# A change to a kernel

A Trainium2 kernel in raw Bass. Each change is traced through the code before it is run; then its result is given, and at the end why.

## The inputs

From the reference program:

~~~python
kernel_name = 'mk_adaln_ffn_d1_seqx_r8_919c57'
~~~

The reference program's inputs, by name, type and shape:

~~~text
x: float32 [16, 128, 128]
fside_Bx1x1024x16_0: float32 [16, 1, 128, 16]
cond_1024: float32 [16, 128]
L0_cond_W: float32 [128, 128]
L0_cond_fc_bias: float32 [128]
L0_ffn_gate_w: float32 [16, 128]
L0_ffn_up_w: float32 [16, 512, 128]
L0_ffn_up_b: float32 [16, 512]
L0_ffn_gw: float32 [16, 512, 128]
L0_ffn_gb: float32 [16, 512]
L0_ffn_down_w: float32 [16, 128, 512]
L0_ffn_down_b: float32 [16, 128]
L0_ffn_sh_gate_w: float32 [256, 128]
L0_ffn_sh_up_w: float32 [256, 128]
L0_ffn_sh_down_w: float32 [128, 256]
~~~

## The kernel

This version passes the check below.

~~~python
from contextlib import ExitStack
import concourse.bass as bass
from concourse import mybir
ALU = mybir.AluOpType
ACT = mybir.ActivationFunctionType
AX_X = mybir.AxisListType.X
F32 = mybir.dt.float32
BF16 = mybir.dt.bfloat16
I32 = mybir.dt.int32
P = 128
B = 16
T = B * P
R = 16
E = 16
CAP = T * 2 // E
CT = CAP // P
F = 512
FC = F // P
SH = 256
SC = SH // P
K = P // E
CH = T // K
HB = CH // P
ROW = P + E
UPPER = [4.0 ** (6 - n) for n in range(7)]
LOWER = [4.0 ** (7 - n) / 65536 for n in range(8)]
STEPS = len(UPPER) + len(LOWER)
C_WT, C_COND, C_FCB = 0, 128, 144
C_FIRST = C_FCB + 1
C_GATE, C_ID, C_J, C_UNIT = C_FIRST, C_FIRST + 240, C_FIRST + 368, C_FIRST + 369
C_NEXT = C_UNIT + 3 * STEPS
C_N = C_NEXT + 3 * STEPS
WARM = 8
IN_STEPS, OUT_STEPS = range(0, 14), range(2, STEPS)
SLOTS = B - len(OUT_STEPS)
GATE_AT = P - E
B_ONES, B_HALF, B_LOW, B_IOTA = 0, P, 2 * P, 3 * P
B_BLK = B_IOTA + P * B
B_N = B_BLK + E * B
S_G, S_U, S_D = 0, SH, 2 * SH
S_N = 3 * SH
G_G, G_U, G_GB, G_UB = 0, F, 2 * F, 2 * F + FC
G_N = 2 * F + 2 * FC
def moe_program(nc, xT, fsT, cf, cb, shw, wgu, wd, down_b, out):
    ctx = ExitStack()
    with ctx:
        def sb(name, shape, dt=F32):
            return ctx.enter_context(nc.sbuf_tensor(name, shape, dt))
        def sem(name):
            return ctx.enter_context(nc.semaphore(name))
        table = nc.dram_tensor("h_and_scores", (T, ROW), F32, kind="Internal").ap()
        xT_sb = sb("xT_sb", [P, B, P])
        fsT_sb = sb("fsT_sb", [R, B, P])
        cf_sb = sb("cf_sb", [P, C_N])
        cb_sb = sb("cb_sb", [P, B_N], BF16)
        sh_sb = sb("sh_sb", [P, S_N])
        db_sb = sb("db_sb", [P, E, P])
        wgu_sb = [sb(f"wgu{i}", [P, G_N]) for i in range(2)]
        wd_sb = [sb(f"wd{i}", [P, FC, P]) for i in range(2)]
        biasT = sb("biasT", [P, B])
        weff = sb("weff", [P, B, P])
        hT = sb("hT", [P, T])
        hrow = sb("hrow", [P, B, ROW])
        score = sb("score", [P, CH])
        cand = sb("cand", [P, 3])
        place = sb("place", [P, 1])
        place4 = sb("place4", [P, 1])
        passed = sb("passed", [P, 3])
        coarse = sb("coarse", [P, CH], mybir.dt.uint16)
        fine = sb("fine", [P, CH])
        signs = sb("signs", [P, CH])
        low_half = sb("low_half", [P, CH])
        hits = sb("hits", [P, 2, CH], BF16)
        cnt = sb("cnt", [P, 3], BF16)
        warm = sb("warm", [P, P], BF16)
        spare = sb("spare", [P, 2])
        rank_cnt = sb("rank_cnt", [P, 3], BF16)
        above = sb("above", [P, CH])
        equal = sb("equal", [P, CH])
        zeros = sb("zeros", [P, CH])
        ranks = sb("ranks", [P, 2, CH])
        slot = sb("slot", [P, CH])
        second = sb("second", [P, E, B])
        row_of = sb("row_of", [P, E, B], BF16)
        parts = sb("parts", [P, 2, E, B], BF16)
        sh_silu = [sb(f"sh_silu{i}", [P, SH]) for i in range(2)]
        sh_up = [sb(f"sh_up{i}", [P, SH]) for i in range(2)]
        sh_act = [sb(f"sh_act{i}", [P, SH]) for i in range(2)]
        first = sb("first", [P, B, P])
        onehot = [sb(f"onehot{i}", [P, P, B], BF16) for i in range(2)]
        parts_of = [sb(f"parts_of{i}", [P, CT, 4, B], BF16) for i in range(2)]
        idx_all = sb("idx_all", [P, E, CT], I32)
        idx_g = [sb(f"idx_g{i}", [P, CT], I32) for i in range(2)]
        idx_s = [sb(f"idx_s{i}", [P, CT], I32) for i in range(2)]
        rows = [sb(f"rows{i}", [P, CT, ROW]) for i in range(2)]
        weight = sb("weight", [P, E, CT])
        xinT = [sb(f"xinT{i}", [P, CAP]) for i in range(2)]
        silu = sb("silu", [P, FC, CAP])
        act_sb = [sb(f"act{i}", [P, FC, CAP]) for i in range(2)]
        y_raw = sb("y_raw", [P, CT, P])
        y_sb = [sb(f"y{i}", [P, CT, P]) for i in range(2)]
        bank = [ctx.enter_context(nc.psum_tensor(f"bank{i}", [P, 512], F32)) for i in range(8)]
        WT = cf_sb[:, C_WT:C_WT + P]
        ident = cf_sb[:, C_ID:C_ID + P]
        token = cf_sb[:, C_J:C_J + 1]
        ones = cb_sb[:, B_ONES:B_ONES + P]
        half = cb_sb[:, B_HALF:B_HALF + P]
        halves = score[:].bitcast(mybir.dt.uint16).rearrange("p (c two) -> p c two", two=2)
        lower = cb_sb[:, B_LOW:B_LOW + P]
        iota = cb_sb[:, B_IOTA:B_IOTA + P * B].rearrange("p (m b) -> p m b", b=B)
        block_at = cb_sb[:, B_BLK:B_BLK + E * B].rearrange("p (e b) -> p e b", b=B)
        ld_fs, ld_wt, ld_cf, ld_cb, warm_ready = (
            sem("ld_fs"), sem("ld_wt"), sem("ld_cf"), sem("ld_cb"), sem("warm_ready"))
        ld_x = [sem(f"ld_x{g}") for g in range(4)]
        ld_sh, ld_db = sem("ld_sh"), sem("ld_db")
        ld_wgu = [sem(f"ld_wgu{i}") for i in range(2)]
        ld_wd = [sem(f"ld_wd{i}") for i in range(2)]
        bias_ready, lowrank_ready, weff_ready = sem("bias_ready"), sem("lowrank_ready"), sem("weff_ready")
        y_ready, h_ready, hrow_T, hrow_ready = sem("y_ready"), sem("h_ready"), sem("hrow_T"), sem("hrow_ready")
        logits_ready, score_ready, scoreT, hscore_ready = (
            sem("logits_ready"), sem("score_ready"), sem("scoreT"), sem("hscore_ready"))
        counted, counted_act, summed, cand_ready, fine_ready, low_ready, coarse_ready = (
            sem("counted"), sem("counted_act"), sem("summed"), sem("cand_ready"), sem("fine_ready"), sem("low_ready"),
            sem("coarse_ready"))
        sh_gu, sh_up_ready, sh_act_ready, sh_down, first_ready = (
            sem("sh_gu"), sem("sh_up_ready"), sem("sh_act_ready"), sem("sh_down"), sem("first_ready"))
        rank_counted, offs_ready, slot_ready, slotT, chain = (
            sem("rank_counted"), sem("offs_ready"), sem("slot_ready"), sem("slotT"), sem("chain"))
        parts_ready, pool_turn, second_ready = sem("parts_ready"), sem("pool_turn"), sem("second_ready")
        table_done = [sem(f"table_done{i}") for i in range(2)]
        first_done = [sem(f"first_done{i}") for i in range(2)]
        onehot_ready, idx_summed, idx_ready = sem("onehot_ready"), sem("idx_summed"), sem("idx_ready")
        gathered = [sem(f"gathered{i}") for i in range(2)]
        scattered = [sem(f"scattered{i}") for i in range(2)]
        xin_T, xin_ready = sem("xin_T"), sem("xin_ready")
        gu_ready, silu_ready, act_ready = sem("gu_ready"), sem("silu_ready"), sem("act_ready")
        down_ready, y_read, y_done = sem("down_ready"), sem("y_read"), sem("y_done")
        def loads(s, e):
            return e // 2 * s + s
        UNROLL = 4
        TURNS = (E - 4) // UNROLL
        sh_bank = [bank[1], bank[7]]
        def shared_behind(n, finish, start):
            if n in OUT_STEPS:
                finish(OUT_STEPS.index(n))
            if n in IN_STEPS:
                start(IN_STEPS.index(n))
        def shared_slot(n, finish, start):
            if len(OUT_STEPS) + n < B:
                finish(len(OUT_STEPS) + n)
            if len(IN_STEPS) + n < B:
                start(len(IN_STEPS) + n)
        block = ctx.enter_context(nc.Block())
        @block.sync
        def _(sp):
            sp.dma_start(fsT_sb[:], fsT).then_inc(ld_fs, 16)
            for g in range(4):
                sp.dma_start(xT_sb[:, 4 * g:4 * g + 4, :], xT[:, 4 * g:4 * g + 4, :]).then_inc(ld_x[g], 16)
            sp.dma_start(cf_sb[:, C_FIRST:], cf[:, C_FIRST:]).then_inc(ld_cf, 16)
            sp.dma_start(cb_sb[:], cb).then_inc(ld_cb, 16)
            sp.dma_start(sh_sb[:], shw).then_inc(ld_sh, 16)
            for e in range(2):
                sp.dma_start(wgu_sb[e][:], wgu[e]).then_inc(ld_wgu[e], 16)
                sp.dma_start(wd_sb[e][:], wd[e]).then_inc(ld_wd[e], 16)
            sp.dma_start(db_sb[:], down_b.partition_broadcast(P)).then_inc(ld_db, 16)
            sp.wait_ge(hrow_ready, 4)
            sp.wait_ge(hscore_ready, 1)
            trows = table.rearrange("(b p) c -> p b c", p=P)
            for n in range(2):
                sp.dma_start(trows[:, 8 * n:8 * n + 8, :], hrow[:, 8 * n:8 * n + 8, :]).then_inc(table_done[n], 16)
            orows = out.rearrange("b p c -> p b c")
            for n in range(2):
                sp.wait_ge(first_ready, 8 * n + 8)
                sp.dma_start(orows[:, 8 * n:8 * n + 8, :], first[:, 8 * n:8 * n + 8, :]).then_inc(first_done[n], 16)
            def load_gu(e, p):
                sp.wait_ge(act_ready, e * FC - FC)
                sp.dma_start(wgu_sb[p][:], wgu[bass.ds(e, 1)].rearrange("o p c -> (o p) c")).then_inc(ld_wgu[p], 16)
            def load_d(e, p):
                sp.wait_ge(down_ready, e - 1)
                sp.dma_start(wd_sb[p][:], wd[bass.ds(e, 1)].rearrange("o p c d -> (o p) c d")).then_inc(ld_wd[p], 16)
            with sp.Fori(0, (E - 2) // 2) as i:
                for u in range(2):
                    load_gu(i * 2 + (2 + u), u)
                    load_d(i * 2 + (2 + u), u)
            for s in scattered:
                sp.wait_ge(s, 16 * CT * E // 2)
        @block.tensor
        def _(pe):
            def keep_warm(n, to=bank[7]):
                for _ in range(n):
                    pe.matmul(to[:, :], nc.const_aps.tensor(1.0, [P, P], BF16),
                              nc.const_aps.tensor(1.0, [P, 512], BF16), start=True, stop=True)
            keep_warm(WARM)
            def low_rank(g):
                for n in range(4):
                    f = fsT_sb[:, 4 * g + n, :]
                    mm = pe.matmul(bank[g][:, n * P:(n + 1) * P], f, f, start=True, stop=True)
                mm.then_inc(lowrank_ready, 1)
                keep_warm(1)
            def project(g):
                pe.wait_ge(weff_ready, g + 1)
                pe.wait_ge(ld_x[g], 16)
                for n in range(4):
                    mm = pe.matmul(bank[4 + g][:, n * P:(n + 1) * P], weff[:, 4 * g + n, :],
                                   xT_sb[:, 4 * g + n, :], start=True, stop=True)
                mm.then_inc(y_ready, 1)
            def logits(g):
                for k in range(g * 4 // HB, (g + 1) * 4 // HB):
                    pe.wait_ge(h_ready, max(HB * (k + 1), 4))
                    at = C_GATE + GATE_AT - E * k
                    mm = pe.matmul(bank[4][:, 0:CH], cf_sb[:, at:at + P], hT[:, k * CH:(k + 1) * CH],
                                   start=(k == 0), stop=(k == K - 1))
                if g == 3:
                    mm.then_inc(logits_ready, 1)
            def h_rows(g):
                for b in range(4 * g, 4 * g + 4):
                    tr = pe.transpose(bank[g][:, b % 4 * P:(b % 4 + 1) * P], hT[:, b * P:(b + 1) * P], ident)
                tr.then_inc(hrow_T, 1)
            pe.wait_ge(ld_fs, 16)
            low_rank(0)
            low_rank(1)
            project(0)
            low_rank(2)
            project(1)
            low_rank(3)
            project(2)
            pe.wait_ge(ld_cf, 16)
            logits(0)
            project(3)
            h_rows(0)
            logits(1)
            h_rows(1)
            logits(2)
            logits(3)
            h_rows(2)
            h_rows(3)
            def shared_in(t):
                if t > 1:
                    pe.wait_ge(sh_up_ready, t - 1)
                for c in range(2 * SC):
                    mm = pe.matmul(sh_bank[t % 2][:, c * P:(c + 1) * P], sh_sb[:, c * P:(c + 1) * P],
                                   hT[:, t * P:(t + 1) * P], start=True, stop=True)
                mm.then_inc(sh_gu, 1)
            def shared_out(t):
                if t:
                    pe.wait_ge(first_ready, t)
                pe.matmul(bank[2][:, 0:P], xT_sb[:, t, :], ident, start=True, stop=False)
                pe.wait_ge(sh_act_ready, t + 1)
                for c in range(SC):
                    mm = pe.matmul(bank[2][:, 0:P], sh_act[t % 2][:, c * P:(c + 1) * P],
                                   sh_sb[:, S_D + c * P:S_D + (c + 1) * P], start=False, stop=(c == SC - 1))
                mm.then_inc(sh_down, 1)
            def sum_counts(n):
                pe.wait_ge(counted, n + 1)
                pe.matmul(bank[0][:, 0:2], ones, cnt[:, 0:2], start=True, stop=True)
                pe.wait_ge(counted_act, n + 1)
                pe.matmul(bank[0][:, 2:3], half, cnt[:, 2:3], start=True, stop=True).then_inc(summed, 1)
            pe.wait_ge(ld_cb, 16)
            pe.wait_ge(ld_sh, 16)
            pe.wait_ge(hrow_ready, 3)
            keep_warm(4)
            pe.wait_ge(score_ready, 1)
            for h in range(HB):
                tr = pe.transpose(bank[5][:, h * P:(h + 1) * P], score[:, h * P:(h + 1) * P], ident)
            tr.then_inc(scoreT, 1)
            keep_warm(5)
            for n in range(STEPS):
                sum_counts(n)
                shared_behind(n, shared_out, shared_in)
            slot_n = iter(range(SLOTS))
            def shared_next():
                shared_slot(next(slot_n), shared_out, shared_in)
            pe.wait_ge(rank_counted, 1)
            pe.matmul(bank[0][:, 8:10], lower, rank_cnt[:, 1:3], start=True, stop=False)
            pe.matmul(bank[0][:, 8:10], ones, rank_cnt[:, 0:2], start=False, stop=True).then_inc(offs_ready, 1)
            shared_next()
            pe.wait_ge(slot_ready, 1)
            for h in range(HB):
                tr = pe.transpose(bank[3][:, h * P:(h + 1) * P], slot[:, h * P:(h + 1) * P], ident)
            tr.then_inc(slotT, 1)
            keep_warm(6, bank[6])
            def sum_indices(e, p, ahead):
                pe.wait_ge(onehot_ready, e + 1)
                if ahead:
                    pe.wait_ge(idx_ready, e)
                for b in range(B):
                    mm = pe.matmul(bank[0][:, 0:4 * CT], onehot[p][:, :, b],
                                   parts_of[p][:, :, :, b].rearrange("p n q -> p (n q)"),
                                   start=(b == 0), stop=(b == B - 1))
                mm.then_inc(idx_summed, 1)
            def transpose_rows(e, p, ahead):
                pe.wait_ge(gathered[p], loads(16 * CT, e))
                if ahead:
                    pe.wait_ge(xin_ready, e)
                for c in range(CT):
                    tr = pe.transpose(bank[3][:, c * P:(c + 1) * P], rows[p][:, c, 0:P], ident)
                tr.then_inc(xin_T, 1)
            def gate_up(e, p, ahead):
                pe.wait_ge(xin_ready, e + 1)
                pe.wait_ge(ld_wgu[p], loads(16, e))
                for f in range(FC):
                    if ahead:
                        pe.wait_ge(act_ready, e * FC + (f + 1 - FC))
                    pe.matmul(bank[4 + f][:, 0:CAP], wgu_sb[p][:, G_G + f * P:G_G + (f + 1) * P], xinT[p][:],
                              start=True, stop=True)
                    pe.matmul(bank[4 + f][:, CAP:2 * CAP], wgu_sb[p][:, G_U + f * P:G_U + (f + 1) * P],
                              xinT[p][:], start=True, stop=True).then_inc(gu_ready, 1)
            def down(e, p, ahead):
                pe.wait_ge(act_ready, e * FC + FC)
                pe.wait_ge(ld_wd[p], loads(16, e))
                if ahead:
                    pe.wait_ge(y_read, e)
                for c in range(CT):
                    for f in range(FC):
                        mm = pe.matmul(bank[2][:, c * P:(c + 1) * P], act_sb[p][:, f, c * P:(c + 1) * P],
                                       wd_sb[p][:, f, :], start=(f == 0), stop=(f == FC - 1))
                mm.then_inc(down_ready, 1)
            def expert(e, p):
                transpose_rows(e + 1, 1 - p, True)
                gate_up(e, p, True)
                sum_indices(e + 3, 1 - p, True)
                down(e - 1, 1 - p, True)
            sum_indices(0, 0, False)
            shared_next()
            keep_warm(2, bank[6])
            sum_indices(1, 1, True)
            shared_next()
            keep_warm(4, bank[6])
            sum_indices(2, 0, True)
            keep_warm(4, bank[6])
            transpose_rows(0, 0, False)
            pe.wait_ge(sh_up_ready, B)
            gate_up(0, 0, False)
            transpose_rows(1, 1, True)
            sum_indices(3, 1, True)
            pe.wait_ge(first_ready, B)
            with pe.Fori(0, TURNS) as i:
                for u in range(UNROLL):
                    expert(i * UNROLL + (1 + u), (1 + u) % 2)
            for e in range(E - 3, E):
                if e + 1 < E:
                    transpose_rows(e + 1, 1 - e % 2, True)
                gate_up(e, e % 2, True)
                down(e - 1, 1 - e % 2, True)
            down(E - 1, 1, True)
        @block.scalar
        def _(act):
            act.dma_start(cf_sb[:, 0:C_FIRST], cf[:, 0:C_FIRST]).then_inc(ld_wt, 16)
            act.wait_ge(warm_ready, 1)
            act.activation(spare[:, 0:1], warm[:, 0:1], ACT.Gelu)
            act.wait_ge(bias_ready, 1)
            for b in range(B):
                if b % 4 == 0:
                    act.wait_ge(y_ready, b // 4 + 1)
                act.activation(hT[:, b * P:(b + 1) * P], bank[4 + b // 4][:, b % 4 * P:(b % 4 + 1) * P],
                               ACT.Gelu, bias=biasT[:, b:b + 1]).then_inc(h_ready, 1)
            act.wait_ge(logits_ready, 1)
            act.activation(score[:], bank[4][:, 0:CH], ACT.Sigmoid).then_inc(score_ready, 1)
            act.wait_ge(score_ready, 1)
            def second_part():
                act.wait_ge(second_ready, 1)
                act.activation(parts[:, 0], second[:], ACT.Copy, scale=token).then_inc(parts_ready, 1)
            def count_third(n):
                act.wait_ge(cand_ready, n + 1)
                if n:
                    act.wait_ge(summed, n)
                if n == 1:
                    act.wait_ge(coarse_ready, 1)
                if n == len(UPPER):
                    act.wait_ge(fine_ready, 1)
                with nc.allow_low_precision(reason="integers up to 256"):
                    data = (coarse[:] if n else halves[:, :, 1]) if n < len(UPPER) else fine[:]
                    act.activation(signs[:], data, ACT.Sign,
                                   bias=cand[:, 2:3], accum_out=cnt[:, 2:3]).then_inc(counted_act, 1)
            def shared_read(t):
                act.wait_ge(sh_gu, t + 1)
                if t > 1:
                    act.wait_ge(sh_act_ready, t - 1)
                act.activation(sh_silu[t % 2][:], sh_bank[t % 2][:, 0:SH], ACT.Silu)
                act.activation(sh_up[t % 2][:], sh_bank[t % 2][:, SH:2 * SH], ACT.Copy).then_inc(sh_up_ready, 1)
            def shared_y(t):
                act.wait_ge(sh_down, t + 1)
                act.activation(first[:, t, :], bank[2][:, 0:P], ACT.Copy).then_inc(first_ready, 1)
            count_third(0)
            act.activation(coarse[:], halves[:, :, 1], ACT.Copy).then_inc(coarse_ready, 1)
            act.activation(spare[:, 1:2], warm[:, 0:1], ACT.Silu)
            act.activation(low_half[:], halves[:, :, 0], ACT.Copy, scale=1.0 / 65536).then_inc(low_ready, 1)
            for n in range(1, STEPS):
                count_third(n)
                shared_behind(n - 1, shared_y, shared_read)
                if n == 1:
                    act.wait_ge(scoreT, 1)
                    act.activation(hrow[:, :, P:ROW].rearrange("p (k h) e -> p h k e", h=HB),
                                   bank[5][:, 0:CH].rearrange("p (h k e) -> p h k e", h=HB, k=K), ACT.Copy
                                   ).then_inc(hscore_ready, 1)
            shared_behind(STEPS - 1, shared_y, shared_read)
            for n in range(SLOTS):
                if n == 1:
                    second_part()
                shared_slot(n, shared_y, shared_read)
            def read_rows(e, p, ahead):
                act.wait_ge(gathered[p], loads(16 * CT, e))
                act.activation(weight[:, bass.ds(e, 1), :].rearrange("p o c -> p (o c)"),
                               rows[p][:, :, bass.ds(P + e, 1)].rearrange("p c o -> p (c o)"), ACT.Copy)
                act.wait_ge(xin_T, e + 1)
                if ahead:
                    act.wait_ge(gu_ready, e * FC - FC)
                act.activation(xinT[p][:], bank[3][:, 0:CAP], ACT.Copy).then_inc(xin_ready, 1)
            def silus(e, p, ahead):
                for f in range(FC):
                    act.wait_ge(gu_ready, e * FC + (f + 1))
                    if ahead:
                        act.wait_ge(act_ready, e * FC + (f + 1 - FC))
                    act.activation(silu[:, f, :], bank[4 + f][:, 0:CAP], ACT.Silu,
                                   bias=wgu_sb[p][:, G_GB + f:G_GB + f + 1]).then_inc(silu_ready, 1)
            act.wait_ge(ld_wgu[0], 16)
            read_rows(0, 0, False)
            silus(0, 0, False)
            read_rows(1, 1, False)
            with act.Fori(0, TURNS) as i:
                for u in range(UNROLL):
                    e = i * UNROLL + (1 + u)
                    read_rows(e + 1, u % 2, True)
                    act.wait_ge(ld_wgu[1 - u % 2], loads(16, e))
                    silus(e, 1 - u % 2, True)
            for e in range(E - 3, E):
                if e + 1 < E:
                    read_rows(e + 1, (e + 1) % 2, True)
                act.wait_ge(ld_wgu[e % 2], loads(16, e))
                silus(e, e % 2, True)
        @block.gpsimd
        def _(pool):
            def shared_mul(t, p, ahead):
                pool.wait_ge(sh_up_ready, t + 1)
                if ahead:
                    pool.wait_ge(sh_down, t - 1)
                pool.tensor_tensor(sh_act[p][:], sh_silu[p][:], sh_up[p][:], ALU.mult).then_inc(sh_act_ready, 1)
            for t in range(2):
                shared_mul(t, t, False)
            with pool.Fori(1, len(IN_STEPS) // 2) as i:
                for u in range(2):
                    shared_mul(i * 2 + u, u, True)
            pool.wait_ge(second_ready, 1)
            pool.wait_ge(ld_cb, 16)
            pool.tensor_tensor(parts[:, 1], second[:], block_at, ALU.mult).then_inc(parts_ready, 1)
            shared_mul(B - 2, 0, True)
            def gather(e, p, ahead):
                pool.wait_ge(idx_ready, e + 1)
                if ahead:
                    pool.wait_ge(xin_ready, e - 1)
                pool.sem_inc(pool_turn, 1)
                for c in range(CT):
                    pool.indirect_dma_start(rows[p][:, c, :], None, table,
                                            bass.IndirectOffsetOnAxis(ap=idx_g[p][:, c:c + 1], axis=0)
                                            ).then_inc(gathered[p], 16)
            def scatter(e, p):
                pool.wait_ge(y_done, e + 1)
                pool.wait_ge(scattered[1 - p], (e + 1) // 2 * (16 * CT))
                pool.sem_inc(pool_turn, 1)
                for c in range(CT):
                    pool.indirect_dma_start(out.rearrange("b p c -> (b p) c"),
                                            bass.IndirectOffsetOnAxis(ap=idx_s[p][:, c:c + 1], axis=0),
                                            y_sb[p][:, c, :], None, compute_op=ALU.add
                                            ).then_inc(scattered[p], 16)
            for n in range(2):
                pool.wait_ge(table_done[n], 16)
            gather(0, 0, False)
            shared_mul(B - 1, 1, True)
            gather(1, 1, False)
            gather(2, 0, True)
            gather(3, 1, True)
            for n in range(2):
                pool.wait_ge(first_done[n], 16)
            with pool.Fori(0, TURNS) as i:
                for u in range(UNROLL):
                    gather(i * UNROLL + (4 + u), u % 2, True)
                    scatter(i * UNROLL + u, u % 2)
            for e in range(E - 4, E):
                scatter(e, e % 2)
        @block.vector
        def _(dve):
            linked = [0]
            def link(ins):
                linked[0] += 1
                ins.then_inc(chain, 1)
                dve.wait_ge(chain, linked[0])
            dve.memset(warm[:], 0.0).then_inc(warm_ready, 1)
            dve.memset(zeros[:], 0.0)
            dve.memset(rank_cnt[:], 0.0)
            dve.wait_ge(ld_wt, 16)
            dve.tensor_scalar(biasT[:], cf_sb[:, C_COND:C_COND + B], cf_sb[:, C_FCB:C_FCB + 1], None, ALU.add
                              ).then_inc(bias_ready, 1)
            for g in range(4):
                dve.wait_ge(lowrank_ready, g + 1)
                dve.scalar_tensor_tensor(weff[:, 4 * g:4 * g + 4, :],
                                         bank[g][:, :].rearrange("p (b o) -> p b o", b=4), 1.0 / (P * R),
                                         WT[:, None, :].broadcast_to([P, 4, P]), ALU.mult, ALU.add
                                         ).then_inc(weff_ready, 1)
            for g in range(4):
                dve.wait_ge(hrow_T, g + 1)
                dve.tensor_copy(hrow[:, 4 * g:4 * g + 4, 0:P], bank[g][:, :].rearrange("p (b o) -> p b o", b=4)
                                ).then_inc(hrow_ready, 1)
            dve.wait_ge(ld_cf, 16)
            link(dve.tensor_copy(cand[:], cf_sb[:, C_NEXT:C_NEXT + 3]))
            dve.engine_nop().then_inc(cand_ready, 1)
            dve.wait_ge(ld_cb, 16)
            for p in range(2):
                dve.tensor_scalar(parts_of[p][:, 0, 0, :], block_at[:, 0, :], 0.0, token, ALU.mult, ALU.add)
                dve.tensor_copy(parts_of[p][:, 0, 1, :], block_at[:, 0, :])
                link(dve.memset(parts_of[p][:, 1, 0:2, :], 0.0))
            dve.wait_ge(score_ready, 1)
            for n in range(STEPS):
                upper = n < len(UPPER)
                data = (coarse[:] if n else halves[:, :, 1]) if upper else fine[:]
                first_step = n in (0, len(UPPER))
                last_step = n in (len(UPPER) - 1, STEPS - 1)
                if n == 1:
                    dve.wait_ge(coarse_ready, 1)
                for j in range(2):
                    c = dve.tensor_scalar(hits[:, j, :], data, cand[:, j:j + 1], -CH / 2, ALU.is_ge, ALU.add,
                                          accum_out=cnt[:, j:j + 1])
                c.then_inc(counted, 1)
                if not first_step:
                    link(dve.tensor_scalar(place4[:], place[:], 4.0, None, ALU.mult))
                dve.wait_ge(summed, n + 1)
                link(dve.tensor_scalar(passed[:], bank[0][:, 0:3], float(CAP - T // 2),
                                       0.0 if first_step else place4[:], ALU.is_ge, ALU.add,
                                       accum_out=place[:]))
                if not last_step:
                    unit = C_UNIT + 3 * n
                    nxt = C_NEXT + 3 * (n + 1)
                    dve.scalar_tensor_tensor(cand[:], cf_sb[:, unit:unit + 3], place[:],
                                             cf_sb[:, nxt:nxt + 3], ALU.mult, ALU.add).then_inc(cand_ready, 1)
                    dve.wait_ge(cand_ready, n + 2)
                elif upper:
                    dve.wait_ge(low_ready, 1)
                    dve.scalar_tensor_tensor(fine[:], coarse[:], place[:], low_half[:], ALU.subtract,
                                             ALU.add).then_inc(fine_ready, 1)
                    nxt = C_NEXT + 3 * (n + 1)
                    dve.tensor_copy(cand[:], cf_sb[:, nxt:nxt + 3]).then_inc(cand_ready, 1)
                    dve.wait_ge(cand_ready, n + 2)
            link(dve.tensor_scalar(place4[:], place[:], LOWER[-1], None, ALU.mult))
            dve.tensor_scalar(above[:], fine[:], place4[:], None, ALU.is_gt)
            link(dve.tensor_scalar(equal[:], fine[:], place4[:], None, ALU.is_equal))
            dve.tensor_tensor_scan(ranks[:, 0, :], above[:], zeros[:], 0.0, ALU.add, ALU.add)
            link(dve.tensor_tensor_scan(ranks[:, 1, :], equal[:], zeros[:], 0.0, ALU.add, ALU.add))
            dve.tensor_copy(rank_cnt[:, 1:3], ranks[:, :, CH - 1]).then_inc(rank_counted, 1)
            dve.wait_ge(offs_ready, 1)
            dve.scalar_tensor_tensor(above[:], ranks[:, 0, :], bank[0][:, 8:9], above[:], ALU.add, ALU.mult)
            link(dve.scalar_tensor_tensor(equal[:], ranks[:, 1, :], bank[0][:, 9:10], equal[:], ALU.add, ALU.mult))
            dve.tensor_tensor(slot[:], above[:], equal[:], ALU.add).then_inc(slot_ready, 1)
            dve.wait_ge(slotT, 1)
            at = bank[3][:, 0:CH].rearrange("p (b e) -> p e b", e=E)
            dve.tensor_scalar(second[:], at, float(P), None, ALU.is_gt).then_inc(second_ready, 1)
            dve.wait_ge(second_ready, 1)
            link(dve.scalar_tensor_tensor(row_of[:], second[:], -float(P), at, ALU.mult, ALU.add))
            def one_hot(e, p, ahead):
                if ahead:
                    dve.wait_ge(idx_summed, e - 1)
                dve.tensor_tensor(onehot[p][:], iota, row_of[:, bass.ds(e, 1), :].broadcast_to([P, P, B]),
                                  ALU.is_equal)
                if not ahead:
                    dve.wait_ge(parts_ready, 2)
                of = parts[:, :, bass.ds(e, 1), :].rearrange("p q o b -> p (q o) b")
                dve.tensor_copy(parts_of[p][:, 1, 2:4, :], of)
                dve.tensor_scalar(parts_of[p][:, 0, 2:4, :], of, -1.0, None, ALU.mult).then_inc(onehot_ready, 1)
            def indices(e, p, ahead):
                dve.wait_ge(idx_summed, e + 1)
                if ahead:
                    dve.wait_ge(gathered[p], loads(16 * CT, e - 2))
                pair = bank[0][:, 0:4 * CT].rearrange("p (n q) -> p n q", q=4)
                with nc.allow_low_precision(reason="token numbers"):
                    dve.tensor_reduce(idx_all[:, bass.ds(e, 1), :].rearrange("p o c -> p (o c)"), pair, AX_X,
                                      ALU.add)
                    dve.tensor_reduce(idx_g[p][:], pair, AX_X, ALU.add).then_inc(idx_ready, 1)
            def gated(e, p, ahead):
                if ahead:
                    dve.wait_ge(down_ready, e - 1)
                for f in range(FC):
                    dve.wait_ge(silu_ready, e * FC + (f + 1))
                    dve.scalar_tensor_tensor(act_sb[p][:, f, :], bank[4 + f][:, CAP:2 * CAP],
                                             wgu_sb[p][:, G_UB + f:G_UB + f + 1], silu[:, f, :],
                                             ALU.add, ALU.mult).then_inc(act_ready, 1)
            def weighted(e, p):
                dve.wait_ge(down_ready, e + 1)
                dve.wait_ge(y_done, e)
                dve.tensor_tensor(y_raw[:], bank[2][:, 0:CT * P].rearrange("p (c d) -> p c d", c=CT),
                                  db_sb[:, bass.ds(e, 1), :].broadcast_to([P, CT, P]), ALU.add
                                  ).then_inc(y_read, 1)
                dve.wait_ge(scattered[p], e // 2 * (16 * CT))
                dve.tensor_copy(idx_s[p][:], idx_all[:, bass.ds(e, 1), :].rearrange("p o c -> p (o c)"))
                dve.wait_ge(y_read, e + 1)
                for c in range(CT):
                    last = dve.tensor_scalar(y_sb[p][:, c, :], y_raw[:, c, :],
                                             weight[:, bass.ds(e, 1), c], None, ALU.mult)
                last.then_inc(y_done, 1)
            one_hot(0, 0, False)
            indices(0, 0, False)
            one_hot(1, 1, False)
            one_hot(2, 0, True)
            indices(1, 1, False)
            dve.wait_ge(ld_db, 16)
            dve.wait_ge(ld_wgu[0], 16)
            one_hot(3, 1, True)
            indices(2, 0, True)
            gated(0, 0, False)
            indices(3, 1, True)
            with dve.Fori(0, TURNS) as i:
                for u in range(UNROLL):
                    e = i * UNROLL + (1 + u)
                    p = (1 + u) % 2
                    one_hot(e + 3, 1 - p, True)
                    dve.wait_ge(ld_wgu[p], loads(16, e))
                    gated(e, p, True)
                    indices(e + 3, 1 - p, True)
                    weighted(e - 1, 1 - p)
            for e in range(E - 3, E):
                dve.wait_ge(ld_wgu[e % 2], loads(16, e))
                gated(e, e % 2, True)
                weighted(e - 1, 1 - e % 2)
            weighted(E - 1, 1)
def kernel(x, fside_Bx1x1024x16_0, cond_1024, L0_cond_W, L0_cond_fc_bias, L0_ffn_gate_w, L0_ffn_up_w, L0_ffn_up_b,
           L0_ffn_gw, L0_ffn_gb, L0_ffn_down_w, L0_ffn_down_b, L0_ffn_sh_gate_w, L0_ffn_sh_up_w, L0_ffn_sh_down_w):
    import ml_dtypes
    import numpy as np
    import concourse.bacc as bacc
    from concourse.bass_utils import run_bass_kernel_spmd
    f32 = np.float32
    p = np.arange(P)
    cf = np.zeros((P, C_N), f32)
    cf[:, C_WT:C_WT + P] = np.transpose(L0_cond_W)
    cf[:, C_COND:C_COND + B] = np.transpose(cond_1024)
    cf[:, C_FCB] = L0_cond_fc_bias
    cf[:, C_GATE + GATE_AT:C_GATE + GATE_AT + E] = np.transpose(L0_ffn_gate_w)
    cf[:, C_ID:C_ID + P] = np.eye(P)
    cf[:, C_J] = p
    for n in range(STEPS):
        unit = (UPPER + LOWER)[n]
        half = 0.5 if n < len(UPPER) else 0.5 / 65536
        cf[:, C_UNIT + 3 * n:C_UNIT + 3 * n + 3] = unit, unit, -unit
        cf[:, C_NEXT + 3 * n:C_NEXT + 3 * n + 3] = unit, 2 * unit, half - 3 * unit
    cb = np.zeros((P, B_N), f32)
    same = p[:, None] % E == p[None, :] % E
    cb[:, B_ONES:B_ONES + P] = same
    cb[:, B_HALF:B_HALF + P] = 0.5 * same
    cb[:, B_LOW:B_LOW + P] = same & (p[:, None] // E < p[None, :] // E)
    cb[:, B_IOTA:B_IOTA + P * B] = np.repeat(p + 1, B)
    cb[:, B_BLK:B_BLK + E * B] = np.tile((P * np.arange(B)).reshape(K, HB).T.ravel(), E)
    cb = cb.astype(ml_dtypes.bfloat16)
    def down_layout(w):
        h = w.shape[-1]
        v = np.swapaxes(np.asarray(w), -1, -2)
        v = v.reshape(v.shape[:-2] + (h // P, P, P))
        return np.ascontiguousarray(np.moveaxis(v, -3, -2))
    def bias_layout(v):
        return np.moveaxis(np.asarray(v).reshape(E, FC, P), 1, 2)
    arrays = {
        "xT": np.ascontiguousarray(np.transpose(x, (2, 0, 1))),
        "fsT": np.ascontiguousarray(np.transpose(np.asarray(fside_Bx1x1024x16_0)[:, 0], (2, 0, 1))),
        "cf": cf,
        "cb": cb,
        "shw": np.concatenate([np.transpose(L0_ffn_sh_gate_w), np.transpose(L0_ffn_sh_up_w),
                               down_layout(L0_ffn_sh_down_w).reshape(P, SH)], axis=1),
        "wgu": np.concatenate([np.swapaxes(np.asarray(L0_ffn_gw), 1, 2), np.swapaxes(np.asarray(L0_ffn_up_w), 1, 2),
                               bias_layout(L0_ffn_gb), bias_layout(L0_ffn_up_b)], axis=2),
        "wd": down_layout(L0_ffn_down_w),
        "down_b": np.ascontiguousarray(L0_ffn_down_b),
    }
    nc = bacc.Bacc("TRN2", target_bir_lowering=False, num_devices=1)
    args = [nc.dram_tensor(f"in_{n}", a.shape, mybir.dt.from_np(a.dtype), kind="ExternalInput").ap()
            for n, a in arrays.items()]
    out = nc.dram_tensor("out_0", (B, P, P), F32, kind="ExternalOutput").ap()
    moe_program(nc, *args, out)
    r = run_bass_kernel_spmd(nc, [{f"in_{n}": a for n, a in arrays.items()}], core_ids=[0])
    return r.results[0]["out_0"]
~~~

## The check

Each version is built for the chip and then run in the instruction-level simulator with its race detector on. The run must end, and the outputs must be finite and agree with the reference within bounds. A version can fail by a data race, a semaphore race, a deadlock, NaN or inf, wrong values, a read of memory that it has not written, or a refusal by the build. The simulator fills memory that was never written with NaN and refuses most reads of bytes that still belong to an earlier tile.

## Change 1, to the kernel above

~~~diff
--- before.py
+++ after.py
@@ -7,6 +7,7 @@
 F32 = mybir.dt.float32
 BF16 = mybir.dt.bfloat16
 I32 = mybir.dt.int32
+F32R = mybir.dt.float32r
 P = 128
 B = 16
 T = B * P
@@ -55,7 +56,7 @@
         cb_sb = sb("cb_sb", [P, B_N], BF16)
         sh_sb = sb("sh_sb", [P, S_N])
         db_sb = sb("db_sb", [P, E, P])
-        wgu_sb = [sb(f"wgu{i}", [P, G_N]) for i in range(2)]
+        wgu_sb = [sb(f"wgu{i}", [P, G_N]) for i in range(4)]
         wd_sb = [sb(f"wd{i}", [P, FC, P]) for i in range(2)]
         biasT = sb("biasT", [P, B])
         weff = sb("weff", [P, B, P])
@@ -94,7 +95,10 @@
         idx_s = [sb(f"idx_s{i}", [P, CT], I32) for i in range(2)]
         rows = [sb(f"rows{i}", [P, CT, ROW]) for i in range(2)]
         weight = sb("weight", [P, E, CT])
-        xinT = [sb(f"xinT{i}", [P, CAP]) for i in range(2)]
+        x_hi = [sb(f"x_hi{i}", [P, CAP], F32R) for i in range(2)]
+        x_lo = [sb(f"x_lo{i}", [P, CAP], F32R) for i in range(2)]
+        w_hi = [sb(f"w_hi{i}", [P, 2 * F], F32R) for i in range(2)]
+        w_lo = [sb(f"w_lo{i}", [P, 2 * F], F32R) for i in range(2)]
         silu = sb("silu", [P, FC, CAP])
         act_sb = [sb(f"act{i}", [P, FC, CAP]) for i in range(2)]
         y_raw = sb("y_raw", [P, CT, P])
@@ -113,7 +117,7 @@
             sem("ld_fs"), sem("ld_wt"), sem("ld_cf"), sem("ld_cb"), sem("warm_ready"))
         ld_x = [sem(f"ld_x{g}") for g in range(4)]
         ld_sh, ld_db = sem("ld_sh"), sem("ld_db")
-        ld_wgu = [sem(f"ld_wgu{i}") for i in range(2)]
+        ld_wgu = [sem(f"ld_wgu{i}") for i in range(4)]
         ld_wd = [sem(f"ld_wd{i}") for i in range(2)]
         bias_ready, lowrank_ready, weff_ready = sem("bias_ready"), sem("lowrank_ready"), sem("weff_ready")
         y_ready, h_ready, hrow_T, hrow_ready = sem("y_ready"), sem("h_ready"), sem("hrow_T"), sem("hrow_ready")
@@ -132,11 +136,12 @@
         onehot_ready, idx_summed, idx_ready = sem("onehot_ready"), sem("idx_summed"), sem("idx_ready")
         gathered = [sem(f"gathered{i}") for i in range(2)]
         scattered = [sem(f"scattered{i}") for i in range(2)]
-        xin_T, xin_ready = sem("xin_T"), sem("xin_ready")
+        xin_T, x_hi_ready, x_lo_ready = sem("xin_T"), sem("x_hi_ready"), sem("x_lo_ready")
+        w_hi_ready, w_lo_ready = sem("w_hi_ready"), sem("w_lo_ready")
         gu_ready, silu_ready, act_ready = sem("gu_ready"), sem("silu_ready"), sem("act_ready")
         down_ready, y_read, y_done = sem("down_ready"), sem("y_read"), sem("y_done")
-        def loads(s, e):
-            return e // 2 * s + s
+        def loads(s, e, slots=2):
+            return e // slots * s + s
         UNROLL = 4
         TURNS = (E - 4) // UNROLL
         sh_bank = [bank[1], bank[7]]
@@ -162,6 +167,8 @@
             for e in range(2):
                 sp.dma_start(wgu_sb[e][:], wgu[e]).then_inc(ld_wgu[e], 16)
                 sp.dma_start(wd_sb[e][:], wd[e]).then_inc(ld_wd[e], 16)
+            for e in range(2, 4):
+                sp.dma_start(wgu_sb[e][:], wgu[e]).then_inc(ld_wgu[e], 16)
             sp.dma_start(db_sb[:], down_b.partition_broadcast(P)).then_inc(ld_db, 16)
             sp.wait_ge(hrow_ready, 4)
             sp.wait_ge(hscore_ready, 1)
@@ -173,15 +180,17 @@
                 sp.wait_ge(first_ready, 8 * n + 8)
                 sp.dma_start(orows[:, 8 * n:8 * n + 8, :], first[:, 8 * n:8 * n + 8, :]).then_inc(first_done[n], 16)
             def load_gu(e, p):
-                sp.wait_ge(act_ready, e * FC - FC)
+                sp.wait_ge(act_ready, e * FC - 3 * FC)
                 sp.dma_start(wgu_sb[p][:], wgu[bass.ds(e, 1)].rearrange("o p c -> (o p) c")).then_inc(ld_wgu[p], 16)
             def load_d(e, p):
                 sp.wait_ge(down_ready, e - 1)
                 sp.dma_start(wd_sb[p][:], wd[bass.ds(e, 1)].rearrange("o p c d -> (o p) c d")).then_inc(ld_wd[p], 16)
-            with sp.Fori(0, (E - 2) // 2) as i:
-                for u in range(2):
-                    load_gu(i * 2 + (2 + u), u)
-                    load_d(i * 2 + (2 + u), u)
+            with sp.Fori(0, TURNS) as i:
+                for u in range(UNROLL):
+                    load_gu(i * UNROLL + (4 + u), u)
+                    load_d(i * UNROLL + (2 + u), u % 2)
+            for e in range(E - 2, E):
+                load_d(e, e % 2)
             for s in scattered:
                 sp.wait_ge(s, 16 * CT * E // 2)
         @block.tensor
@@ -291,20 +300,23 @@
             def transpose_rows(e, p, ahead):
                 pe.wait_ge(gathered[p], loads(16 * CT, e))
                 if ahead:
-                    pe.wait_ge(xin_ready, e)
+                    pe.wait_ge(x_lo_ready, e)
                 for c in range(CT):
                     tr = pe.transpose(bank[3][:, c * P:(c + 1) * P], rows[p][:, c, 0:P], ident)
                 tr.then_inc(xin_T, 1)
             def gate_up(e, p, ahead):
-                pe.wait_ge(xin_ready, e + 1)
-                pe.wait_ge(ld_wgu[p], loads(16, e))
+                pe.wait_ge(x_lo_ready, e + 1)
+                pe.wait_ge(w_lo_ready, e * 2 + 2)
                 for f in range(FC):
                     if ahead:
                         pe.wait_ge(act_ready, e * FC + (f + 1 - FC))
-                    pe.matmul(bank[4 + f][:, 0:CAP], wgu_sb[p][:, G_G + f * P:G_G + (f + 1) * P], xinT[p][:],
-                              start=True, stop=True)
-                    pe.matmul(bank[4 + f][:, CAP:2 * CAP], wgu_sb[p][:, G_U + f * P:G_U + (f + 1) * P],
-                              xinT[p][:], start=True, stop=True).then_inc(gu_ready, 1)
+                    for n in range(2):
+                        w = slice(n * F + f * P, n * F + (f + 1) * P)
+                        to = bank[4 + f][:, n * CAP:(n + 1) * CAP]
+                        pe.matmul(to, w_hi[p][:, w], x_hi[p][:], start=True, stop=False)
+                        pe.matmul(to, w_hi[p][:, w], x_lo[p][:], start=False, stop=False)
+                        mm = pe.matmul(to, w_lo[p][:, w], x_hi[p][:], start=False, stop=True)
+                    mm.then_inc(gu_ready, 1)
             def down(e, p, ahead):
                 pe.wait_ge(act_ready, e * FC + FC)
                 pe.wait_ge(ld_wd[p], loads(16, e))
@@ -405,29 +417,47 @@
                 act.wait_ge(xin_T, e + 1)
                 if ahead:
                     act.wait_ge(gu_ready, e * FC - FC)
-                act.activation(xinT[p][:], bank[3][:, 0:CAP], ACT.Copy).then_inc(xin_ready, 1)
-            def silus(e, p, ahead):
+                act.activation(x_hi[p][:], bank[3][:, 0:CAP], ACT.Copy).then_inc(x_hi_ready, 1)
+            def upper_weights(e, n, p, slot, ahead):
+                if n == 0:
+                    act.wait_ge(ld_wgu[slot], loads(16, e, 4))
+                    if ahead:
+                        act.wait_ge(gu_ready, e * FC - FC)
+                act.activation(w_hi[p][:, n * F:(n + 1) * F], wgu_sb[slot][:, n * F:(n + 1) * F], ACT.Copy
+                               ).then_inc(w_hi_ready, 1)
+            def silus(e, p, slot, ahead, next_slot, then=True):
                 for f in range(FC):
                     act.wait_ge(gu_ready, e * FC + (f + 1))
                     if ahead:
                         act.wait_ge(act_ready, e * FC + (f + 1 - FC))
                     act.activation(silu[:, f, :], bank[4 + f][:, 0:CAP], ACT.Silu,
-                                   bias=wgu_sb[p][:, G_GB + f:G_GB + f + 1]).then_inc(silu_ready, 1)
-            act.wait_ge(ld_wgu[0], 16)
+                                   bias=wgu_sb[slot][:, G_GB + f:G_GB + f + 1]).then_inc(silu_ready, 1)
+                    if then and f in (0, 2):
+                        upper_weights(e + 1, f // 2, 1 - p, next_slot, ahead)
+            def scaled(e, p):
+                act.wait_ge(y_read, e + 1)
+                act.wait_ge(scattered[p], e // 2 * (16 * CT))
+                for c in range(CT):
+                    y = act.activation(y_sb[p][:, c, :], y_raw[:, c, :], ACT.Copy,
+                                       scale=weight[:, bass.ds(e, 1), c])
+                y.then_inc(y_done, 1)
+            for n in range(2):
+                upper_weights(0, n, 0, 0, False)
             read_rows(0, 0, False)
-            silus(0, 0, False)
+            silus(0, 0, 0, False, 1)
             read_rows(1, 1, False)
             with act.Fori(0, TURNS) as i:
                 for u in range(UNROLL):
                     e = i * UNROLL + (1 + u)
                     read_rows(e + 1, u % 2, True)
-                    act.wait_ge(ld_wgu[1 - u % 2], loads(16, e))
-                    silus(e, 1 - u % 2, True)
+                    silus(e, 1 - u % 2, (1 + u) % 4, True, (2 + u) % 4)
+                    scaled(e - 1, u % 2)
             for e in range(E - 3, E):
                 if e + 1 < E:
                     read_rows(e + 1, (e + 1) % 2, True)
-                act.wait_ge(ld_wgu[e % 2], loads(16, e))
-                silus(e, e % 2, True)
+                silus(e, e % 2, e % 4, True, (e + 1) % 4, e + 1 < E)
+                scaled(e - 1, (e - 1) % 2)
+            scaled(E - 1, 1)
         @block.gpsimd
         def _(pool):
             def shared_mul(t, p, ahead):
@@ -447,7 +477,7 @@
             def gather(e, p, ahead):
                 pool.wait_ge(idx_ready, e + 1)
                 if ahead:
-                    pool.wait_ge(xin_ready, e - 1)
+                    pool.wait_ge(x_hi_ready, e - 1)
                 pool.sem_inc(pool_turn, 1)
                 for c in range(CT):
                     pool.indirect_dma_start(rows[p][:, c, :], None, table,
@@ -573,52 +603,61 @@
                     dve.tensor_reduce(idx_all[:, bass.ds(e, 1), :].rearrange("p o c -> p (o c)"), pair, AX_X,
                                       ALU.add)
                     dve.tensor_reduce(idx_g[p][:], pair, AX_X, ALU.add).then_inc(idx_ready, 1)
-            def gated(e, p, ahead):
+            def gated(e, p, slot, ahead):
                 if ahead:
                     dve.wait_ge(down_ready, e - 1)
                 for f in range(FC):
                     dve.wait_ge(silu_ready, e * FC + (f + 1))
                     dve.scalar_tensor_tensor(act_sb[p][:, f, :], bank[4 + f][:, CAP:2 * CAP],
-                                             wgu_sb[p][:, G_UB + f:G_UB + f + 1], silu[:, f, :],
+                                             wgu_sb[slot][:, G_UB + f:G_UB + f + 1], silu[:, f, :],
                                              ALU.add, ALU.mult).then_inc(act_ready, 1)
-            def weighted(e, p):
+            def lower_rows(e, p):
+                dve.wait_ge(x_hi_ready, e + 1)
+                dve.tensor_tensor(x_lo[p][:], bank[3][:, 0:CAP], x_hi[p][:], ALU.subtract).then_inc(x_lo_ready, 1)
+            def lower_weights(e, p, slot):
+                for n in range(2):
+                    dve.wait_ge(w_hi_ready, e * 2 + (n + 1))
+                    dve.tensor_tensor(w_lo[p][:, n * F:(n + 1) * F], wgu_sb[slot][:, n * F:(n + 1) * F],
+                                      w_hi[p][:, n * F:(n + 1) * F], ALU.subtract).then_inc(w_lo_ready, 1)
+            def biased(e, p):
                 dve.wait_ge(down_ready, e + 1)
                 dve.wait_ge(y_done, e)
+                dve.tensor_copy(idx_s[p][:], idx_all[:, bass.ds(e, 1), :].rearrange("p o c -> p (o c)"))
                 dve.tensor_tensor(y_raw[:], bank[2][:, 0:CT * P].rearrange("p (c d) -> p c d", c=CT),
                                   db_sb[:, bass.ds(e, 1), :].broadcast_to([P, CT, P]), ALU.add
                                   ).then_inc(y_read, 1)
-                dve.wait_ge(scattered[p], e // 2 * (16 * CT))
-                dve.tensor_copy(idx_s[p][:], idx_all[:, bass.ds(e, 1), :].rearrange("p o c -> p (o c)"))
-                dve.wait_ge(y_read, e + 1)
-                for c in range(CT):
-                    last = dve.tensor_scalar(y_sb[p][:, c, :], y_raw[:, c, :],
-                                             weight[:, bass.ds(e, 1), c], None, ALU.mult)
-                last.then_inc(y_done, 1)
             one_hot(0, 0, False)
             indices(0, 0, False)
             one_hot(1, 1, False)
             one_hot(2, 0, True)
             indices(1, 1, False)
+            lower_weights(0, 0, 0)
             dve.wait_ge(ld_db, 16)
-            dve.wait_ge(ld_wgu[0], 16)
             one_hot(3, 1, True)
             indices(2, 0, True)
-            gated(0, 0, False)
+            lower_rows(0, 0)
+            gated(0, 0, 0, False)
+            lower_weights(1, 1, 1)
             indices(3, 1, True)
+            lower_rows(1, 1)
             with dve.Fori(0, TURNS) as i:
                 for u in range(UNROLL):
                     e = i * UNROLL + (1 + u)
                     p = (1 + u) % 2
+                    lower_rows(e + 1, 1 - p)
                     one_hot(e + 3, 1 - p, True)
-                    dve.wait_ge(ld_wgu[p], loads(16, e))
-                    gated(e, p, True)
+                    gated(e, p, (1 + u) % 4, True)
+                    lower_weights(e + 1, 1 - p, (2 + u) % 4)
                     indices(e + 3, 1 - p, True)
-                    weighted(e - 1, 1 - p)
+                    biased(e - 1, 1 - p)
             for e in range(E - 3, E):
-                dve.wait_ge(ld_wgu[e % 2], loads(16, e))
-                gated(e, e % 2, True)
-                weighted(e - 1, 1 - e % 2)
-            weighted(E - 1, 1)
+                if e + 1 < E:
+                    lower_rows(e + 1, 1 - e % 2)
+                gated(e, e % 2, e % 4, True)
+                if e + 1 < E:
+                    lower_weights(e + 1, 1 - e % 2, (e + 1) % 4)
+                biased(e - 1, 1 - e % 2)
+            biased(E - 1, 1)
 def kernel(x, fside_Bx1x1024x16_0, cond_1024, L0_cond_W, L0_cond_fc_bias, L0_ffn_gate_w, L0_ffn_up_w, L0_ffn_up_b,
            L0_ffn_gw, L0_ffn_gb, L0_ffn_down_w, L0_ffn_down_b, L0_ffn_sh_gate_w, L0_ffn_sh_up_w, L0_ffn_sh_down_w):
     import ml_dtypes
~~~

### Trace

1. Hunks in the diff's order.
- `F32R` added. `wgu_sb` goes from 2 to 4 buffers. `xinT` is replaced by `x_hi`, `x_lo`, `w_hi` and `w_lo`, two of each, float32r.
- `ld_wgu` goes to 4 semaphores. `xin_ready` is replaced by `x_hi_ready` and `x_lo_ready`; `w_hi_ready` and `w_lo_ready` are added; `loads` gains `slots`.
- SP: two more first loads, `load_gu` threshold, new loop over `TURNS`, tail `load_d`.
- PE: `transpose_rows` (bank 3), `gate_up` with three products per half (banks 4-7).
- ACT: `x_hi` write, `upper_weights`, slot argument in `silus`, new `scaled` (reads `y_raw` and `weight`, writes `y_sb`).
- Pool: `gather` waits on `x_hi_ready`.
- DVE: `lower_rows`, `lower_weights`; `weighted` becomes `biased`, which writes `idx_s` and `y_raw`; the `ld_wgu` waits go.

2. Space. CAP=256, F=512, G_N=1032. Growth is 2×4128 for `wgu`, 4×1024-2048 for x, and 4×4096 for w: 26,688 bytes. Summing all the buffers gives about 158,000 bytes per partition against about 208 KiB usable, so it fits.

3. Operands. `x_lo` takes one PSUM tensor and one SBUF tensor on DVE, within the one-PSUM-input limit. `w_lo` takes two SBUF inputs, both starting at partition 0. Matmul operands are all float32r and the output is fp32 in one bank. Is the accumulation broken by two groups in one bank? The n=0 group ends before the n=1 `start=True`, so the bits it clears belong to a finished group. The three products hi·hi, hi·lo and lo·hi drop only lo·lo, which is tiny.

4. Who fills `wgu_sb[2]` and `wgu_sb[3]` first? SP loads them with `range(2, 4)`. `load_gu(e)` then waits `act_ready >= 4e-12`: e=4 waits 4 (gated(0) done), e=9 waits 24 (gated(5) done), e=15 waits 48 (gated(11) done). The old tenant of the slot is e-4. Its readers are `upper_weights`, `lower_weights`, the silu bias and `gated`; the first three precede gated(e-4) through `w_lo_ready`, `gu_ready` and `silu_ready`. Closed.

5. Is the DVE read of `wgu_sb` ordered now that its load waits are gone? `lower_weights` waits `w_hi_ready >= 2e+n+1`, which ACT increments after `ld_wgu[slot] >= e//4*16+16`. For e=0 that is 16, for e=5 it is 32, for e=15 it is 64. `gated` follows `silu_ready`. Ordered through ACT.

6. Reuse of `w_hi[p]`: `upper_weights(e)` waits `gu_ready >= 4e-4`, so gate_up(e-2) is complete, and that had waited `w_lo_ready >= 2(e-2)+2`, so the DVE reads of the old half are over too. e=2 waits 4; e=15 waits 56. `w_lo` follows from `w_hi_ready`. `x_hi[p]` uses the same threshold in `read_rows`, and `x_lo` follows it.

7. Bank 3. PE transposes, ACT reads, then DVE reads after `x_hi_ready`. The next transpose waits `x_lo_ready >= e`, so neither reader overlaps it, and ACT and DVE do not read it together.

8. `gather(e)` waits `x_hi_ready >= e-1`, i.e. read_rows(e-2) finished, whose own `xin_T` wait covers the transposes. `rows[p]` is free then. This closes.

9. SP order for deadlock: gu4 (act 4), d2 (down 1), gu5 (act 8), d3 (down 2), gu6 (12), d4 (3), gu7 (16), d5 (4), gu8 (20). gated(4) needs gu4, issued first; down(2) needs d2, issued before gu5. The tail issues d14 and d15. DVE first trips: lower_weights(0) before gated(0), lower_rows(1) before the loop; PE gate_up(1) can then proceed. ACT scaled(0) waits `y_read` 1, which needs down(0) and no later ACT work. No cycle appears.

10. `scaled(e)` waits `y_read >= e+1` and `scattered[p] >= e//2*32`. For e=2 that is 32, the completion of scatter(0), so `y_sb[0]` is safe. `y_raw` is safe by `y_done >= e` in `biased`. `weight` for e was written before `x_hi_ready`, PE and `gu_ready` came back to ACT. All three hold.

11. `idx_s[p]`. The old code had `dve.wait_ge(scattered[p], e // 2 * (16 * CT))` before `dve.tensor_copy(idx_s[p][:], ...)`. The new `biased` has only `dve.wait_ge(down_ready, e + 1)` and `dve.wait_ge(y_done, e)` before that copy; the scattered wait now sits in ACT's `scaled`, which comes after `biased`. Does another path order scatter(e-2), the last reader of `idx_s[p]`?

12. Case e=2, slot 0, reader scatter(0). `y_done >= 2` means scaled(1) is done; scaled(1) waited `scattered[1] >= 0`, which is no wait. `down_ready >= 3` means down(2), behind transpose_rows(4), which needs `gathered[0] >= 96`, gather(4). In the Pool loop gather(4) stands before scatter(0), so its completion says nothing of scatter(0). DVE's indices(6) also waits `gathered[0] >= 96`, gather(4) again. Gather(5), which would follow scatter(0), is first demanded by transpose_rows(5), issued by PE after down(2). `pool_turn` is never waited on.

13. Middle case e=8: scaled(7) waited `scattered[1] >= 96`, the scatters 1, 3 and 5. The reader is scatter(6), slot 0. Gather(10) is required and precedes scatter(6) in Pool's order. Nothing orders it either. Last case e=15: scaled(14) waited `scattered[0] >= 224`, scatters up to 12; `idx_s[1]` was read by scatter(13). Scatter(14) would wait for 13, but nothing here waits for scatter(14). Same gap. Whether the index read counts for Pool at issue or for the DMA, it has no edge to the DVE write.

14. Weighing. Loads, splits, banks and waits of the new pipeline close, and no hang is visible. Remaining is the unordered overwrite of `idx_s[p]` against scatter(e-2), present from e=2 on. On most timings the indices are read long before, so values would survive, but the race detector should report two unordered accesses to SBUF. The forecast is a data race.

Verdict before the run: it fails with a data race (chance of passing: 12 in 100).

### Result

The version failed with a data race.

~~~text
RaceCondition: Single-core race (core 0)
WRITE(idx_s0) without proper synchronization with prior op READ(idx_s0) that updates scattered0 to 16, but this WRITE only waited on scattered0 >= 0.
Prior Instruction I-1845 :  PL DMACopy out=[dt.float32@out_0_set:[[128, 2048], [1, 128]]] in=[dt.float32@y0_set:[[256, 128], [1, 128]], dt.int32@idx_s0_set:[[2, 128], [1, 1]], R[Pool_last_index_1843]] queue=qPoolDynamic mode=Copy oob_is_err=True cce_op=AluOpType.add single_packet=False ant_dge_precooked=False  update:S[scattered0]+=16
Current Instruction I-2432 : DVE TensorCopy out=[dt.int32@idx_s0_set:[[2, 128], [1, 2]]] in=[dt.int32@idx_all_set:R[DVE_tmp_2435][[32, 128], [1, 2]]] 
~~~

## Trying a fix

Steps 11 and 12 found this fault. The message's READ(idx_s0) is scatter(0)'s first copy, taking scattered0 to 16; the TensorCopy in `biased` is the WRITE. DVE must wait for both copies, 32 at e=2, before overwriting the indices, hence before `y_read` releases `scaled`.

~~~diff
--- before.py
+++ after.py
@@ -623,4 +623,5 @@
                 dve.wait_ge(down_ready, e + 1)
                 dve.wait_ge(y_done, e)
+                dve.wait_ge(scattered[p], e // 2 * (16 * CT))
                 dve.tensor_copy(idx_s[p][:], idx_all[:, bass.ds(e, 1), :].rearrange("p o c -> p (o c)"))
                 dve.tensor_tensor(y_raw[:], bank[2][:, 0:CT * P].rearrange("p (c d) -> p c d", c=CT),
~~~

The threshold is 32 for e=2 and 224 for e=15, so scatter(e-2) has finished before `idx_s[p]` changes. It cannot hang: `y_done >= e` already released that scatter, and the Pool gathers before it need only indices and rows DVE has passed. No space is added. The remaining risk is a hidden fault or wrong values in the float32r split, which the first run never reached the end of. Chance of passing: 85 in 100.

The patched version passed the check.

The run confirms that the wait closes the race and that the rest of the change, float32r split included, meets the check; the patched version was not run on a chip. The patch cures the fault. It gives up the overlap of the `y_raw` add with scatter(e-2), which the kernel before the change allowed, and makes the same wait in ACT's `scaled` redundant. Moving the index copy to `scaled`, behind that wait, is another place, untested.

## Why change 1 failed

The message shows an overwrite without a wait that covers the earlier reader. A wait on another engine would cover it too, but only where the write is itself ordered after that wait. Before the change, `weighted` held wait and copy together on DVE. The Trainium skill's page "Trainium Architecture — The Big Picture" says that engines run in parallel and that unsynchronised access to the same memory is a real hazard. A chip could therefore scatter rows by the wrong indices if Pool lags far enough. Not run.

The trace in hindsight. The forecast was right, and for the real cause. Step 11 decided it by setting the removed wait against the two left in `biased`. Step 12 closed the indirect path through Pool's order of gathers and scatters. The recounts hold: 26,688 bytes of growth, and thresholds 32, 96 and 224.

To carry over. When a function's work is split between two engines, list for each wait in the old body every read and write it guarded. Check that each of them still has that wait, or an edge covering it, ahead of it on the engine that now does it.
